# A change to a kernel

A Trainium2 kernel in raw Bass. Each change is traced through the code before it is run; then its result is given, and at the end why.

## The inputs

From the reference program:

~~~python
kernel_name = 'mk_recurrent_d1_jaxref_r8_7c90e2'
_drawn_inputs = setup_inputs
def setup_inputs(seed: int=0):
    np.random.seed(seed)
    _w = jnp.asarray
    def _L0_attn_setup():
        import jax, jax.numpy as jnp
        import numpy as np
        D_MODEL = 256
        NUM_HEADS = 16
        HEAD_DIM = D_MODEL // NUM_HEADS
        SCALE = HEAD_DIM ** (-0.5)
        ALPHA = 1.0
        key = jax.random.key(seed)
        ks = jax.random.split(key, 9)
        B, T = (2, 256)
        s = 0.02
        w = lambda k: jax.random.normal(k, (D_MODEL, D_MODEL), jnp.float32) * s
        b = lambda k: jax.random.normal(k, (D_MODEL,), jnp.float32) * s
        return {'x': jax.random.normal(ks[0], (B, T, D_MODEL), jnp.float32), 'q_w': w(ks[1]), 'q_b': b(ks[2]), 'k_w': w(ks[3]), 'k_b': b(ks[4]), 'v_w': w(ks[5]), 'v_b': b(ks[6]), 'o_w': w(ks[7]), 'o_b': b(ks[8])}
    _L0_attn_in = _L0_attn_setup()
    def _L0_ffn_setup():
        import jax, jax.numpy as jnp
        import numpy as np
        NUM_EXPERTS = 8
        HIDDEN = 256
        INTER = 256
        TOP_K = 2
        key = jax.random.key(seed)
        ks = jax.random.split(key, 7)
        hidden_states = jax.random.normal(ks[0], (4, 256, HIDDEN), dtype=jnp.float32)
        gate_w = jax.random.normal(ks[1], (HIDDEN, NUM_EXPERTS), dtype=jnp.float32) * 0.02
        fc1_w = jax.random.normal(ks[2], (NUM_EXPERTS, HIDDEN, INTER), dtype=jnp.float32) * 0.02
        fc1_b = jnp.zeros((NUM_EXPERTS, INTER), dtype=jnp.float32)
        fc2_w = jax.random.normal(ks[3], (NUM_EXPERTS, INTER, HIDDEN), dtype=jnp.float32) * 0.02
        fc2_b = jnp.zeros((NUM_EXPERTS, HIDDEN), dtype=jnp.float32)
        alpha = jax.random.normal(ks[4], (NUM_EXPERTS,), dtype=jnp.float32)
        return {'hidden_states': hidden_states, 'gate_w': gate_w, 'fc1_w': fc1_w, 'fc1_b': fc1_b, 'fc2_w': fc2_w, 'fc2_b': fc2_b, 'alpha': alpha}
    _L0_ffn_in = _L0_ffn_setup()
    _d = {'L0_attn_x': _L0_attn_in['x'], 'L0_attn_q_w': _L0_attn_in['q_w'], 'L0_attn_q_b': _L0_attn_in['q_b'], 'L0_attn_k_w': _L0_attn_in['k_w'], 'L0_attn_k_b': _L0_attn_in['k_b'], 'L0_attn_v_w': _L0_attn_in['v_w'], 'L0_attn_v_b': _L0_attn_in['v_b'], 'L0_attn_o_w': _L0_attn_in['o_w'], 'L0_attn_o_b': _L0_attn_in['o_b'], 'L0_ffn_gate_w': _L0_ffn_in['gate_w'], 'L0_ffn_fc1_w': _L0_ffn_in['fc1_w'], 'L0_ffn_fc1_b': _L0_ffn_in['fc1_b'], 'L0_ffn_fc2_w': _L0_ffn_in['fc2_w'], 'L0_ffn_fc2_b': _L0_ffn_in['fc2_b'], 'L0_ffn_alpha': _L0_ffn_in['alpha']}
    _x0 = _d['L0_attn_x']
    _d['L0_attn_x'] = jax.random.normal(jax.random.fold_in(jax.random.key(seed), 1), (4, 1024, 256), dtype=_x0.dtype)
    del _x0
    return _d
def setup_inputs(seed=0):
    import zlib
    import numpy as np
    out = dict(_drawn_inputs(seed))
    spreads = {'L0_ffn_fc1_b': (0.0, 0.8), 'L0_ffn_fc2_b': (0.0, 0.8)}
    factors = {'L0_attn_q_w': 8.0,
     'L0_attn_q_b': 8.0,
     'L0_attn_k_w': 8.0,
     'L0_attn_k_b': 8.0,
     'L0_attn_v_w': 8.0,
     'L0_attn_v_b': 8.0,
     'L0_attn_o_w': 8.0,
     'L0_attn_o_b': 8.0,
     'L0_ffn_gate_w': 8.0,
     'L0_ffn_fc1_w': 8.0,
     'L0_ffn_fc2_w': 8.0,
     'L0_ffn_alpha': 8.0}
    for name, (base, spread) in spreads.items():
        noise = np.random.default_rng([zlib.crc32(name.encode()), seed]).standard_normal(out[name].shape)
        drawn = base * np.exp(spread * noise) if base else spread * noise
        out[name] = jnp.asarray(drawn.astype(out[name].dtype))
    for name, factor in factors.items():
        out[name] = (out[name] * factor).astype(out[name].dtype)
    return out
~~~

## The kernel

This version passes the check below. Parts that the changes do not touch are left out, as marked.

~~~python
import concourse.bass as bass
from concourse import mybir
from contextlib import ExitStack
fp32 = mybir.dt.float32
bf16 = mybir.dt.bfloat16
f32r = mybir.dt.float32r
i32 = mybir.dt.int32
ALU = mybir.AluOpType
ACT = mybir.ActivationFunctionType
AX = mybir.AxisListType
P = 128
B, T, D = 4, 1024, 256
# ... lines 13 to 15 left out
KT = D // P
# ... lines 17 to 25 left out
K_PART = (0, 0, 1)
# ... lines 27 to 31 left out
SCORE_ROWS = DATA_ROWS + DECAY_ROWS
ALL_ROWS = SCORE_ROWS + NSPLIT
ROW_TILE = P // 2
SIDES_OF_ARRAY = 2
HP = HQ // SIDES_OF_ARRAY
assert ALL_ROWS <= ROW_TILE
HALF_P = P // 2
def pieces():
# ... lines 40 to 49 left out
    for groups, width in plan:
        for blocks in groups:
            for side in FIRST_SIDE:
                found.append((side, blocks, width))
    return found
FIRST_SIDE = (0, 1)
PIECES = pieces()
NP = len(PIECES)
def slices():
    whole = lambda jb, c: [[(jb, h, 0)] for h in range(HQ)]
    two = lambda jb, other, at_: [[(jb, h, 0), (other, h, at_)] for h in range(HQ)]
    shared = lambda jb: [[(jb, h, 0), (jb, h + SIDES_OF_ARRAY, BANK // 2)] for h in range(SIDES_OF_ARRAY)]
    plan = [(0, whole(0, 0)), (0, two(1, 3, 3 * P)), (0, shared(2))]
    plan += [(1, whole(jb, 1)) for jb in range(TB // 2 + 1)]
    plan += [(1, two(5, 7, 3 * P)), (1, shared(6))]
    return plan
GROUPS = slices()
NG = len(GROUPS)
HALVES = [(g, c, parts) for g, (c, units) in enumerate(GROUPS) for parts in units]
NU = len(HALVES)
END_OF = [sum(len(units) for _, units in GROUPS[:g + 1]) for g in range(NG)]
FIRST_OF_C = (0, [c for c, _ in GROUPS].index(1))
LAST_OF_C = (FIRST_OF_C[1] - 1, NG - 1)
NSLOT = 8
RING = 2 * NSLOT
def first_column(jb, c):
    return max(P * jb, c * BANK)
ITEMS_AFTER = (3, 1, 1, 1, 0, 0, 2, 2, 0, 1, 0, 2, 1, 1, 4, 0, 1, 0, 2, 1, 0, 2, 1, 0, 2, 1, 1, 1, 1, 2, 1, 0, 2, 0, 1, 1)
# ... lines 78 to 84 stand in the diff
BETWEEN_BATCHES = ((25, 27, 29), (NU + 5, NU + 6, NU + 8))
COUNTS_STEP = 22
MAXIMA_STEP = 26
PIECE_BANKS, SCORE_BANKS = 4, 3
LAST_BANKS = 6
OUT_BANK = 7
assert len(BATCH_AFTER) == len(ITEMS_BEFORE_BATCH) == NB and len(ITEMS_AFTER) == NU
SHARES_STEP = 27
COUNTS_AT = 20
ROUTE_FROM = 3
AHEAD = 14
AHEAD_OF_MAXIMA = 4
PACE = 2
STORE_BESIDE = 8
NLOAD = 2 * SIDES_OF_ARRAY * len(K_PART)
def stream(ahead, more=2):
# ... lines 101 to 103 left out
    return [item for item in items if item[1] <= more]
# ... lines 105 to 113 left out
LAST_ITEM = PRO + 1 + WIN * (NQ - 2) + len(stream(1, more=1))
# ... lines 115 to 128 left out
NORMALISE_BESIDE = {tile + n: (b, n) for b, tile in ((1, 12), (2, 31), (3, 50)) for n in range(A_PIECES)}
X_PAIRS_BESIDE = range(25, SLOTS, 3)
CT = BANK // P
CHUNKS = 2
assert CHUNKS * CT == TB
PLAIN = 1
HALF = CT // 2
TRANSPOSE_AT = (1, 2)
DECAYS_AT = (1, 4, 6)
assert len(DECAYS_AT) == AUG
WARMING = 16
AUG_AT = 16512
EXPERTS_AT = AUG_AT + 4 * 2 * AUG * HP * T
FIRST_BANK = (6, 3)
ZERO_TILES = E
KEY_WEIGHTS = ("wk", "kb")
# ... lines 145 to 151 stand in the diff
assert DEEP == PAIRS
AHEAD_OF_PRODUCT = 2
EARLY_FREE = 6
def skewed(stages, begin):
    for n in range(begin, SLOTS):
        for what, ahead in stages:
            if 0 <= n + ahead < SLOTS:
                what(n + ahead, (n + ahead) % STEP)
def first_item(q):
    return PRO + WIN * q + (q > 0)
def items_of(q):
    items = stream(1, more=NQ - 1 - q)
    return items[:COUNTS_AT] + [("counts", 0, 0)] + items[COUNTS_AT:] if q == 0 else items
def items_at(i, n):
    steps = 8 * CHUNKS * (B - PLAIN)
# ... lines 167 to 172 stand in the diff
    for m in range(AHEAD_OF_PRODUCT):
        ahead(m)
    for m in range(NT // 2):
        what(m)
        if m + AHEAD_OF_PRODUCT < NT // 2:
            ahead(m + AHEAD_OF_PRODUCT)
def attention_moe_kernel(nc, x, wqT, wkT, wvT, woT, qb, kb, vb, ob, gate, w1, b1, w2, b2, alpha,
                         ident_f, ident_b, mask_neg, mask_negT, before, k_rows, q_rows, numbers, empty_rows, out):
    x_t = x.rearrange("b (t p) d -> p (b t) d", p=P)
    out_t = out.rearrange("b (t p) d -> p (b t) d", p=P)
    ctx = ExitStack()
    with ctx:
        def sb(name, shape, dt=fp32):
            return ctx.enter_context(nc.sbuf_tensor(name, shape, dt))
        def sem(name):
            return ctx.enter_context(nc.semaphore(name))
# ... lines 189 to 219 left out
        key_rows = sb("key_rows", [P, 3 * HALF_P], bf16)
        query_rows = sb("query_rows", [P, 3 * HALF_P], bf16)
        key_mask = sb("key_mask", [P, HALF_P], bf16)
        query_mask = sb("query_mask", [P, HALF_P], bf16)
# ... lines 224 to 247 left out
        parts = [cut_parts()]
        last_parts = at[0]
        parts += [cut_parts()]
# ... lines 251 to 317 left out
        sums = sb("sums", [P, B, P])
        mxa = sb("mxa", [P, HQ, TB + TB // 2])
        msplit = sb("msplit", [P, NSPLIT * TB * HQ])
        mT = sb("mT", [NSPLIT * TB * HQ, P])
        veps = sb("veps", [P, CT])
        std = sb("std", [P, CT])
        rstd = sb("rstd", [P, CHUNKS, CT])
        shift = sb("shift", [P, CHUNKS, CT])
        ps = ctx.enter_context(nc.psum_tensor("ps", [P, 8 * BANK], fp32))
        def bank(n, k=1):
            return ps[:, n * BANK:(n + k) * BANK]
        def piece_bank(base, i):
            return bank((base + i) % PIECE_BANKS)
        def score_bank(q, i):
            return bank(i % LAST_BANKS) if is_last(q) else bank(PIECE_BANKS + i % SCORE_BANKS)
        def prob_slot(q, i):
# ... lines 334 to 347 stand in the diff
        passed = sem("passed")
        gap_ready = sem("gap_ready"); gexp_ready = sem("gexp_ready")
        picked = sem("picked"); counts_out = sem("counts_out"); shares_ready = sem("shares_ready")
        route_step = sem("route_step"); summed = sem("summed"); bases_ready = sem("bases_ready"); routed = sem("routed")
        zeros_set = sem("zeros_set"); pads_ready = sem("pads_ready"); xs_zero = sem("xs_zero")
        rows_ready = sem("rows_ready"); x_moved = sem("x_moved"); scattered = sem("scattered")
        row_taken = sem("row_taken")
        moe_w_in = sem("moe_w_in")
        ones_set = sem("ones_set"); vq_ready = sem("vq_ready")
        aug_in = [sem(f"aug_in{n}") for n in range(AUG)]
        piece_done = sem("piece_done"); piece_used = sem("piece_used")
        m_split = sem("m_split"); mT_ready = sem("mT_ready"); m_in = sem("m_in")
        s_done = sem("s_done"); exp_done = sem("exp_done")
        pv_done = sem("pv_done"); o_out = sem("o_out")
        o_stored = [sem(f"o_stored{c}") for c in range(2)]; sums_in = sem("sums_in"); inverse_ready = sem("inverse_ready")
        inverse_out = sem("inverse_out"); inverse_in = sem("inverse_in"); a_normed = sem("a_normed")
        xg_in = [sem(f"xg_in{n}") for n in range(CH)]
        t1_done = sem("t1_done"); xgT_out = sem("xgT_out"); l1_done = sem("l1_done"); h_out = sem("h_out")
        g_done = sem("g_done"); w1_ready = sem("w1_ready"); l2_done = sem("l2_done")
        y_out = sem("y_out"); y_stored = [sem(f"y_stored{n}") for n in range(STEP)]
        x_all_in = sem("x_all_in"); a_in = [sem(f"a_in{b}") for b in range(B)]
        ya_in = [sem(f"ya_in{n}") for n in range(DEEP_Y)]
# ... lines 370 to 376 stand in the diff
        at_num += NT
        is_ahead = num_sb[:, at_num:at_num + E * E].rearrange("p (e f) -> p e f", e=E)
        at_num += E * E
        tile_index = num_sb[:, at_num:at_num + SLOTS]
        at_num += SLOTS
        y_row_f = num_sb[:, at_num:at_num + 2 * NT]
        at_num += 2 * NT
        assert at_num == numbers.shape[1]
        def spread(ap, n):
            return bass.AP(ap.tensor, ap.offset, [list(x) for x in ap.ap] + [[0, n]])
        def over(ap, n):
            return bass.AP(ap.tensor, ap.offset, [list(ap.ap[0]), [0, n]] + [list(x) for x in ap.ap[1:]])
        def many_zeros(n):
            return bass.AP(zeros.tensor, zeros.offset, [list(zeros.ap[0]), [0, n], [1, D]])
        best, first, second, gap, gexp, where, norm, low = col
        block = ctx.enter_context(nc.Block())
        @block.sync
        def _(sp):
            for c in range(CHUNKS):
                sp.sem_inc(parts_out[c], 16 * 4)
                sp.sem_inc(xn_out[c], 16)
            def load_masks():
# ... lines 399 to 408 stand in the diff
            sp.dma_start(idf[:, :], ident_f).then_inc(ident_in, 16)
            loads = {"wk": (wk_sb[:, :, :], weights(wkT)), "wq": (wq_sb[:, :, :], weights(wqT)),
                     "qb": (qb_sb[:, :], qb), "kb": (kb_sb[:, :], kb), "vb": (vb_sb[:, :], vb),
                     "wv": (wvg_sb[:, :, 0:D], weights(wvT)), "gate": (wvg_sb[:, :, D:D + E], weights(gate)),
                     "before": (before_sb[:, :], before),
                     "num": (num_sb[:, :], numbers), "alpha": (alpha_sb[:, :], alpha),
                     "wo": (wo_sb[:, :, :], weights(woT)), "ob": (ob_sb[:, :], ob)}
            for name in KEY_WEIGHTS:
                sp.dma_start(*loads[name]).then_inc(key_in, 16)
            for name in WEIGHTS:
                sp.dma_start(*loads[name]).then_inc(weights_in, 16)
            sp.dma_start(xb[1], x_t[:, CT:CHUNKS * CT, :]).then_inc(x_second, 16)
            def store_normalised(i, b, c):
                sp.wait_ge(xn_ready, i + 1)
                sp.wait_ge(xn_half, 1)
                sp.dma_start(xn_t[:, bass.ds(TB * b + CT * c, CT), :], xnb[c]).then_inc(xn_out[c], 16)
            def chunk(b, c, more):
                i = CHUNKS * b + c
                if more == 0:
                    load_maxima(0, 0)
                for n, (side, m) in enumerate(SIDES):
# ... lines 430 to 447 stand in the diff
            def load_rows(q, n, g):
                part, side, of_array = g // (2 * SIDES_OF_ARRAY), g // SIDES_OF_ARRAY % 2, g % SIDES_OF_ARRAY
                aug, src, parts_ = ((k_aug, k_parts, K_PART), (q_aug, q_parts, Q_PART))[side]
                first = ROW_TILE * of_array + HD * part
                heads = src[parts_[part], bass.ts(q, QF), :].rearrange("(j r d) t -> r d j t", r=SIDES_OF_ARRAY, d=HD)
                sp.dma_start(aug[n][first:first + HD, :, :].bitcast(fp32), heads[of_array]).then_inc(aug_in[n], 16)
            def load_maxima(q, n):
                sp.wait_ge(mT_ready, q + 1)
                for s in range(NSPLIT):
                    for side in range(SIDES_OF_ARRAY):
                        row, count = ROW_TILE * side + SCORE_ROWS + s, HP * TB
                        dst = k_aug[n][row:row + 1, :, :].bitcast(fp32)
                        first = (SIDES_OF_ARRAY * s + side) * count
                        sp.dma_start(dst.rearrange("o h (t i) -> o (h t) i", t=TB), mT[first:first + count, :]
                                     ).then_inc(m_in, 16)
            def store_head(q, c, h):
# ... lines 464 to 480 left out
                sp.wait_ge(inverse_ready, hi)
                sp.dma_start(of_batches(inv_dram, lo, hi), sums[:, lo:hi, :]).then_inc(inverse_out, 16)
            def load_inverses(n, b, first, count):
                sp.wait_ge(inverse_out, 16 * n + 16)
                if b > 0:
                    sp.wait_ge(a_normed, b)
                per = P // HD
                for g in range(first, first + count):
                    row = inv_dram[KT * per * b + g:KT * per * b + g + 1, :]
                    sp.dma_start(inverse[HD * g:HD * (g + 1), :, :],
                                 bass.AP(row.tensor, row.offset, [[0, HD], [per * T, KT], [1, T]])
                                 ).then_inc(inverse_in, 16)
            def load_a(b):
                sp.dma_start(a_all[:, b, :, :], a_f[:, b, :, :]).then_inc(a_in[b], 16)
            for b in range(B):
# ... lines 496 to 506 stand in the diff
                        sp.wait_ge(s_done, NU * q + 1 + PACE * g // 2)
                        load_rows(q + 2, (n + 2) % AUG, g)
                    if g == STORE_BESIDE and q > 0:
                        store_half(q - 1, 1)
                store_half(q, 0)
                if q + 1 < NQ:
                    load_maxima(q + 1, (n + 1) % AUG)
            window(0, 0)
            per = E // ROUNDS
            for q in range(1, FIRST_TAIL):
                window(q, q % AUG)
                t, r = (q - 1) // AUG, (q - 1) % AUG
                if r < per:
                    e = per * t + r
                    for dst, src in ((w1_sb, w1), (w2_sb, w2)):
# ... lines 522 to 549 left out
            for n in range(CH, SLOTS):
# ... lines 551 to 569 left out
                if n in X_PAIRS_BESIDE:
                    if n == X_PAIRS_BESIDE[0]:
                        sp.wait_ge(s_done, NU * NQ + 1)
# ... lines 573 to 589 left out
        def _(pool):
            nc.gpsimd.memset(zeros, 0.0).then_inc(zeros_set, 1)
            for rows in (key_rows, query_rows):
                nc.gpsimd.memset(rows[:, :], 0.0).then_inc(masks_clear, 1)
            pool.wait_ge(masks_clear, 2)
            for side in range(SIDES_OF_ARRAY):
                row = slice(ROW_TILE * side, ROW_TILE * side + 1)
                nc.gpsimd.memset(key_rows[row, 0:HALF_P], 1.0).then_inc(masks_set, 1)
                nc.gpsimd.memset(query_rows[row, P:P + HALF_P], 1.0).then_inc(masks_set, 1)
                nc.gpsimd.memset(key_mask[row, :], NEG).then_inc(masks_set, 1)
                nc.gpsimd.memset(query_mask[row, :], NEG).then_inc(masks_set, 1)
            pool.wait_ge(masks_set, 4 * SIDES_OF_ARRAY)
# ... lines 602 to 607 left out
            pool.wait_ge(xn_half, 1)
            load_x_chunk(CHUNKS)
            pool.wait_ge(weights_in, 16 * len(WEIGHTS))
            for n, (w, two) in enumerate(((wvg_sb, wvg_two), (wq_sb, wq_two))):
                pool.wait_ge(weights_high, n + 2)
                nc.gpsimd.tensor_tensor(two[1], w[:, :, :], two[0].bitcast(fp32), ALU.subtract).then_inc(weights_low, 1)
            def load_decays(n):
                for side in range(SIDES_OF_ARRAY):
                    row = ROW_TILE * side + DATA_ROWS
# ... lines 617 to 643 left out
            pool.wait_ge(consts_in, 16 * NCONST)
# ... lines 645 to 658 left out
            def total(dst, src):
                n = src.shape[-1]
                while n > 2:
                    half = (n + 1) // 2
                    after(nc.gpsimd.tensor_tensor(src[:, :, 0:n - half], src[:, :, 0:n - half], src[:, :, half:n],
                                                  ALU.add))
                    n = half
# ... lines 666 to 691 left out
            def clear_pads(e, q):
# ... lines 693 to 696 left out
                pool.wait_ge(exp_done, NU * q + PADS_STEP + SCORE_BANKS + 1)
# ... lines 698 to 712 left out
            def scatter(q, k):
# ... lines 714 to 719 left out
                for s in range(count):
                    pool.wait_ge(exp_done, NU * q + BETWEEN_BATCHES[k][s] + SCORE_BANKS + 1)
# ... lines 722 to 750 left out
        def _(act):
# ... lines 752 to 755 left out
                act.wait_ge(var_ready, i + 1)
                nc.scalar.activation(std[:, :], veps[:, :], ACT.Sqrt).then_inc(std_ready, 1)
            def take_transposed(i, c, k):
                act.wait_ge(xpose_done, 2 * i + k + 3)
                nc.scalar.activation(xnT_high[c][:, k, :], bank(6), ACT.Copy).then_inc(xT_ready, 1)
            def normalise_first():
                act.wait_ge(rstd_ready, 1)
                act.wait_ge(xn_out[0], 16)
                for t in range(HALF):
                    ins = nc.scalar.activation(xnb[0][:, t, :], xb[0][:, t, :], ACT.Identity,
                                               bias=shift[:, 0, t:t + 1], scale=rstd[:, 0, t:t + 1])
                ins.then_inc(xn_ready, 1)
            def take_values(i, b, c, t):
                act.wait_ge(v_done, 4 * i + t + 1)
                nc.scalar.activation(v_all[:, bass.ts(b, HQ), CT * c + t, :],
                                     bank(7)[:, 0:D].rearrange("p (g f) -> p g f", f=QF), ACT.Copy)
# ... lines 772 to 778 stand in the diff
                                         bias=(kbs_sb, qb_sb)[side][:, m:m + 1]).then_inc(first_done, 1)
                    if n in TRANSPOSE_AT and more > 0:
                        take_transposed(i + 1, 1 - c, TRANSPOSE_AT.index(n))
                    take_values(i, b, c, n)
                    if n == 0 and more == 1:
                        act.wait_ge(rstd_ready, CHUNKS * B)
                        nc.scalar.activation(std[:, :], veps[:, :], ACT.Exp)
                    if n == 1 and more > 1:
                        roots(i + 2)
            roots(0)
            normalise_first()
            act.wait_ge(key_in, 16 * len(KEY_WEIGHTS))
            nc.scalar.activation(wk_two[0], wk_sb[:, :, :], ACT.Identity, scale=SCALE).then_inc(weights_high, 1)
            take_transposed(0, 0, 0)
            act.wait_ge(weights_in, 16 * len(WEIGHTS))
            nc.scalar.activation(wvg_two[0], wvg_sb[:, :, :], ACT.Copy).then_inc(weights_high, 1)
            nc.scalar.activation(wq_two[0], wq_sb[:, :, :], ACT.Copy).then_inc(weights_high, 1)
            act.wait_ge(bias_ready, 1)
            roots(1)
# ... lines 798 to 804 stand in the diff
                act.wait_ge(pv_done, batches_done(q, LAST_OF_C[c]))
                nc.scalar.activation(oT[:, BANK * c:BANK * (c + 1)], bank(OUT_BANK), ACT.Copy).then_inc(o_out, 1)
# ... lines 807 to 813 stand in the diff
                    act.wait_ge(s_done, NU * q + i + 2)
                    nc.scalar.activation(prob_slot(q, i), score_bank(q, i), ACT.Exp).then_inc(exp_done, 1)
                    for c in range(2):
                        of = q + (i - EVACUATE[c]) // NU
                        if i == EVACUATE[c] % NU and 0 <= of and (of, c) < (NQ - 2, 1):
                            evacuate(of, c)
                    if i == SHARES_STEP and first:
                        act.wait_ge(gap_ready, 1)
                        nc.scalar.activation(gexp, gap, ACT.Exp).then_inc(gexp_ready, 1)
            window(0, first=True)
            for q in range(1, NQ):
                window(q)
            nc.scalar.activation(std[:, :], veps[:, :], ACT.Gelu)
            def x_evacuate(n, j):
                act.wait_ge(t1_done, n + 1 + CH)
                nc.scalar.activation(xgT[j % CH], bank(j % 2)[:, 0:D], ACT.Copy).then_inc(xgT_out, 1)
# ... lines 830 to 860 left out
        def _(dve):
# ... lines 862 to 864 left out
            def statistics(i, b, c):
                if i == 1:
                    dve.wait_ge(x_second, 16)
# ... lines 868 to 871 left out
                for t in range(CT):
                    if i == 0 and t % HALF == 0:
                        dve.wait_ge(x_half[t // HALF], 16)
# ... lines 875 to 893 left out
            def rest(i, c, n):
                side, m = SIDES[n]
                dve.wait_ge(first_done, 4 * i + n + 1)
                nc.vector.scalar_tensor_tensor(parts[c][n][:, 1, :].bitcast(f32r), bank(4 + n % 2),
                                               (kbs_sb, qb_sb)[side][:, m:m + 1], parts[c][n][:, 0, :],
                                               ALU.add, ALU.subtract).then_inc(proj_out, 1)
            def chunk(b, c, more, item=lambda n: None):
                i = CHUNKS * b + c
                for n in range(4):
                    item(2 * n)
                    rest(i, c, n)
                    if n in TRANSPOSE_AT and more > 0:
                        take_low(i + 1, 1 - c, TRANSPOSE_AT.index(n), bank(6))
                    item(2 * n + 1)
                    if n == 0 and more > 1:
                        statistics(i + 2, b + 1, c)
                    if n == 3 and more > 1:
# ... lines 911 to 913 left out
            def reduce_piece(s, banks, piece):
                dve.wait_ge(piece_done, s + 1)
                side, blocks, width = PIECES[piece]
# ... lines 917 to 919 left out
                if n == 1:
                    head = HP * side + blocks[0][2]
                    dst = mxa[:, head:head + 1, cols[0]]
                    src = src.rearrange("p (h j) -> p h j", h=1)
                elif cols[0] == cols[-1]:
                    dst = mxa[:, HP * side:HP * (side + 1), cols[0]]
                    src = src.rearrange("p (h j) -> p h j", h=HP)
                else:
                    step = cols[-1] - cols[0]
                    dst = mxa[:, HP * side:HP * (side + 1), cols[0]:cols[-1] + 1:step].rearrange("p h t -> p t h")
# ... lines 930 to 940 left out
            def take_maxima(q, s, banks):
                dve.wait_ge(piece_done, s + 1)
                if q > 0:
                    dve.wait_ge(m_in, 16 * NSPLIT * SIDES_OF_ARRAY * q)
# ... lines 945 to 973 left out
            ins.then_inc(xn_half, 1)
            dve.wait_ge(key_in, 16 * len(KEY_WEIGHTS))
            nc.vector.tensor_scalar(kbs_sb[:, :], kb_sb[:, :], SCALE, None, ALU.mult).then_inc(bias_ready, 1)
            dve.wait_ge(weights_high, 1)
            nc.vector.scalar_tensor_tensor(wk_two[1], wk_sb[:, :, :], SCALE, wk_two[0].bitcast(fp32),
                                           ALU.mult, ALU.subtract).then_inc(wk_low, 1)
            dve.wait_ge(xpose_done, 4)
            dve.wait_ge(xT_ready, 1)
            nc.vector.tensor_copy(xnT_high[0][:, 1, :], bank(FIRST_BANK[1])).then_inc(xT_ready, 1)
            for k in range(KT):
                take_low(0, 0, k, bank(FIRST_BANK[k]))
            statistics(1, 0, 1)
            inverse_roots(1, 1)
            for b in range(PLAIN):
                for c in range(CHUNKS):
                    chunk(b, c, (B - b) * CHUNKS - c - 1)
            ahead_of_windows = iter(list(enumerate(stream(0))))
            def next_items(i):
# ... lines 992 to 999 stand in the diff
                for c in range(CHUNKS):
                    chunk(b, c, (B - b) * CHUNKS - c - 1, next_items(CHUNKS * (b - PLAIN) + c))
            step = [0]
            def after(ins):
                step[0] += 1
                ins.then_inc(gate_step, 1)
            def settled():
                dve.wait_ge(gate_step, step[0])
            index = over(e_index, NT)
            def choose(values, top, chosen):
                after(nc.vector.tensor_reduce(top, values, AX.X, ALU.max))
                yield
                settled()
                after(nc.vector.tensor_tensor(gat[0], values, spread(top, E), ALU.is_lt))
                yield
# ... lines 1015 to 1083 left out
                settled()
                after(nc.vector.tensor_scalar(past, e_index, float(P), float(SLOTS * P), ALU.mult, ALU.add))
                yield
                settled()
                after(nc.vector.scalar_tensor_tensor(past, rows_of_all, 0.5, past, ALU.mult, ALU.add))
                yield
                settled()
                after(nc.vector.tensor_tensor(past, past, upto, ALU.mult))
                yield
                settled()
                after(nc.vector.tensor_tensor(pad_f, pad_f, past, ALU.max))
                yield
                settled()
                nc.vector.tensor_copy(pad_slot[:, :], pad_f).then_inc(pads_ready, 1)
            def follow(q, beside=iter(()), begin=0, every=1):
                for i, item in enumerate(items_of(q)):
# ... lines 1100 to 1105 stand in the diff
            for q in range(3, NQ - 1):
                follow(q)
            def evacuate(q, c):
                dve.wait_ge(o_stored[c], 16 * 2 * HQ * q)
                dve.wait_ge(pv_done, batches_done(q, LAST_OF_C[c]))
                nc.vector.tensor_copy(oT[:, BANK * c:BANK * (c + 1)], bank(OUT_BANK)).then_inc(o_out, 1)
            evacuate(NQ - 2, 1)
            evacuate(NQ - 1, 0)
            dve.wait_ge(sums_in, 16)
            for b in range(B - 1):
                invert_sums(b)
            def take_first_weights(n):
                e = dve.value_load(tile_expert[0:1, bass.ds(n, 1)], min_val=0, max_val=E - 1)
                nc.vector.tensor_copy(w1_now[n], w1_sb[:, bass.ds(e * KT, KT), :]).then_inc(w1_ready, 1)
            def x_evacuate_first(n):
                dve.wait_ge(t1_done, n + 1 + CH)
# ... lines 1122 to 1207 left out
        @block.tensor
        def _(pe):
            pe.sem_inc(xpose_done, 2)
            pe.sem_inc(s_done, 1)
            pe.sem_inc(t1_done, CH)
            def transposes(i, c, k):
                if i > 0:
                    pe.wait_ge(xT_low, 2 * i + k)
                else:
                    pe.wait_ge(xn_half, 1)
                pe.wait_ge(xn_ready, i + 1)
                for t in range(CT):
                    ins = nc.tensor.transpose(bank(6 if i > 0 else FIRST_BANK[k])[:, t * P:(t + 1) * P], xnb[c][:, t, k * P:(k + 1) * P], idf[:, :])
                ins.then_inc(xpose_done, 1)
            def project(i, c, n):
                side, m = SIDES[n]
# ... lines 1224 to 1229 stand in the diff
                            pe.wait_ge(wk_low, 1)
                        else:
                            pe.wait_ge(weights_low, 2)
                    if s == 2 and n == 0:
                        pe.wait_ge(xT_low, 2 * i + 2)
                    for k in range(KT):
                        ins = nc.tensor.matmul(bank(4 + n % 2), w[:, k, m * P:(m + 1) * P], xT[:, k, :],
                                               start=(s == 0 and k == 0), stop=(s == 2 and k == KT - 1))
                ins.then_inc(proj_done, 1)
            def values(i, c, t):
                pe.wait_ge(v_out, 4 * i + t)
                if i == 0 and t == 0:
                    pe.wait_ge(weights_low, 1)
                for s, (xT, w) in enumerate(((xnT_high[c], wvg_two[0]), (xnT_high[c], wvg_two[1]), (xnT_low[c], wvg_two[0]))):
                    for k in range(KT):
                        ins = nc.tensor.matmul(bank(7)[:, 0:D + E], xT[:, k, t * P:(t + 1) * P], w[:, k, :],
                                               start=(s == 0 and k == 0), stop=(s == 2 and k == KT - 1))
                ins.then_inc(v_done, 1)
            def chunk(b, c, more=B * CHUNKS, item=lambda n: None):
                i = CHUNKS * b + c
                for n in range(4):
                    project(i, c, n)
                    item(2 * n)
                    if n in TRANSPOSE_AT and more > 0:
# ... lines 1254 to 1259 left out
            pe.wait_ge(ident_in, 16)
            for k in range(KT):
                transposes(0, 0, k)
            for b in range(PLAIN):
                for c in range(CHUNKS):
                    chunk(b, c, (B - b) * CHUNKS - c - 1)
            def mask_blocks(rows, mask, later, sooner, out_, first, step, count):
                for half, stationary in enumerate((sooner, later)):
                    begin = first + HALF_P * half
                    cols = [list(out_.ap[0]), [step, count], [1, HALF_P]]
                    dst = bass.AP(out_.tensor, out_.offset + begin, cols)
                    ins = nc.tensor.matmul(dst, stationary[rows, :], over(mask[rows, :], count),
                                           start=False, stop=(half == 1))
                return ins
            def send_piece(n, s, banks, piece):
                side, blocks, width = PIECES[piece]
                rows = rows_of(side, SCORE_ROWS)
                diagonal = blocks[0][1] + width == P * (blocks[0][0] + 1)
                pe.wait_ge(piece_used, s + 1)
                for at_, (ib, lo, hp) in enumerate(blocks):
                    ins = nc.tensor.matmul(banks[:, at_ * width:(at_ + 1) * width],
                                           k_aug[n][rows, hp, ib * P:(ib + 1) * P],
                                           q_aug[n][rows, hp, lo:lo + width], start=(at_ == 0),
                                           stop=(at_ == len(blocks) - 1 and not diagonal))
                if diagonal:
                    ins = mask_blocks(rows_of(side, ROW_TILE), key_mask, key_rows[:, 0:P], key_rows[:, HALF_P:],
# ... lines 1286 to 1298 left out
            def send(q, n, s, banks, item):
# ... lines 1300 to 1304 left out
                else:
                    if piece == 0:
                        pe.wait_ge(aug_in[(n + d) % AUG], 192 * ((q + d) // AUG) + 192)
                        if q + d < AUG:
                            pe.wait_ge(decays_in[q + d], 16 * 2 * SIDES_OF_ARRAY)
                    send_piece((n + d) % AUG, s, banks, piece)
            def half_unit(q, n, i):
# ... lines 1312 to 1314 left out
                if not is_last(q):
                    pe.wait_ge(exp_done, NU * q + i + 1)
                elif i >= PIECE_BANKS:
                    pe.wait_ge(exp_done, NU * q + i + 1 + SCORE_BANKS - LAST_BANKS)
# ... lines 1319 to 1321 left out
                side = parts_[0][1] % SIDES_OF_ARRAY
                rows = rows_of(side, ALL_ROWS)
                diagonal = [col0 for jb, h, col0 in parts_ if P * jb >= c * BANK]
                for jb, h, col0 in parts_:
                    lo, hi = first_column(jb, c), (c + 1) * BANK
                    ins = nc.tensor.matmul(out_[:, col0:col0 + hi - lo],
                                           q_aug[n][rows, h // SIDES_OF_ARRAY, jb * P:(jb + 1) * P],
                                           k_aug[n][rows, h // SIDES_OF_ARRAY, lo:hi], start=(col0 == 0),
                                           stop=(col0 == parts_[-1][2] and not diagonal))
                if diagonal:
                    ins = mask_blocks(rows_of(side, ROW_TILE), query_mask, query_rows[:, 0:P], query_rows[:, HALF_P:],
# ... lines 1333 to 1344 left out
            def send_batch(q, n, b):
# ... lines 1346 to 1350 left out
                pe.wait_ge(exp_done, NU * q + END_OF[BATCHES[b][-1]] + SCORE_BANKS)
# ... lines 1352 to 1354 left out
            def window(q, n, base, items, first=False):
# ... lines 1356 to 1363 left out
                pe.wait_ge(m_in, 16 * NSPLIT * SIDES_OF_ARRAY * (q + 1))
                batch_after = LAST_BATCH_AFTER if is_last(q) else BATCH_AFTER
                for i in range(NU):
                    half_unit(q, n, i)
                    count = ITEMS_AFTER[i] + (first and i == COUNTS_STEP)
                    if i in batch_after:
                        b = batch_after.index(i)
                        send_items(ITEMS_BEFORE_BATCH[b])
                        send_batch(q, n, b)
                        send_items(count - ITEMS_BEFORE_BATCH[b])
                    elif NU + i in BATCH_AFTER and not first:
                        b = BATCH_AFTER.index(NU + i)
                        send_items(ITEMS_BEFORE_BATCH[b])
                        send_batch(q - 1, (n - 1) % AUG, b)
                        send_items(count - ITEMS_BEFORE_BATCH[b])
                    else:
                        send_items(count)
            ahead_of_windows = iter(list(enumerate(stream(0))))
            def next_items(i):
                def after_step(n):
# ... lines 1384 to 1390 stand in the diff
            for b in range(PLAIN, B):
# ... lines 1392 to 1397 stand in the diff
                pe.wait_ge(xg_in[j % CH], 16 * (n // CH) + 16)
                for k in range(KT):
                    ins = nc.tensor.transpose(bank(j % 2)[:, k * P:(k + 1) * P], xg[j % CH][:, k * P:(k + 1) * P],
                                              idf[:, :])
                ins.then_inc(t1_done, 1)
            chosen = {}
            def second_expert(n, j):
                chosen[2] = pe.value_load(tile_expert[0:1, bass.ds(n, 1)], min_val=0, max_val=E - 1)
            def hidden(n, j):
                pe.wait_ge(xgT_out, n + 3)
                pe.wait_ge(w1_ready, n + 1)
                pe.wait_ge(h_out, n + 1)
                for m in range(KT):
                    for k in range(KT):
                        ins = nc.tensor.matmul(bank(2 + j % 2)[:, m * P:(m + 1) * P],
                                               w1_now[j % 2][:, k, m * P:(m + 1) * P], xgT[j % CH][:, k * P:(k + 1) * P],
# ... lines 1414 to 1459 left out
def kernel(**inputs):
# ... lines 1461 to 1463 left out
    def rows(n, m):
# ... lines 1465 to 1480 left out
    numbers = np.concatenate([rows(shape_numbers, P), y_rows], axis=1)
    args = {
# ... lines 1483 to 1489 left out
        "vb": rows(block_("L0_attn_v_b"), P),
        "ob": rows(block_("L0_attn_o_b"), P),
# ... lines 1492 to 1496 left out
        "b2": rows(block_("L0_ffn_fc2_b"), P),
        "alpha": rows(block_("L0_ffn_alpha"), P),
        "ident_f": np.eye(P, dtype=np.float32),
        "ident_b": np.eye(P).astype(bf),
        "mask_neg": np.where(low, 0.0, NEG).astype(bf),
        "mask_negT": np.where(low.T, 0.0, NEG).astype(bf),
# ... lines 1503 to 1518 left out
~~~

## The check

Each version is built for the chip and then run in the instruction-level simulator with its race detector on. The run must end, and the outputs must be finite and agree with the reference within bounds. A version can fail by a data race, a semaphore race, a deadlock, NaN or inf, wrong values, a read of memory that it has not written, or a refusal by the build. The simulator fills memory that was never written with NaN and refuses most reads of bytes that still belong to an earlier tile.

## Change 1, to the kernel above

~~~diff
--- before.py
+++ after.py
@@ -78,7 +78,7 @@
 BATCHES = ((0,), (1, 2), (3,), (4,), (5,), (6,), (7,), (8,), (9,))
 NB = len(BATCHES)
 BATCH_AFTER = (9, 12, 16, 20, 24, 32, 34, NU + 1, NU + 4)
-LAST_BATCH_AFTER = (6, 11, 15, 19, 23, 27, 31, NU - 1)
+LAST_BATCH_AFTER = (7, 13, 18, 22, 26, 30, 33, NU - 1)
 ITEMS_BEFORE_BATCH = (1, 1, 1, 1, 1, 1, 3, 0, 0)
 EVACUATE = (12, NU + 6)
 BATCH_OF = {g: b for b, groups in enumerate(BATCHES) for g in groups}
@@ -145,7 +145,8 @@
 WEIGHTS = ("wq", "qb", "wv", "gate")
 CONSTS = ("later", "sooner", "ones_row", "ones_col")
 LATE_CONSTS = ("num", "before", "alpha", "wo", "ob", "vb")
-NCONST = SIDES_OF_ARRAY * len(CONSTS) + len(LATE_CONSTS)
+NMASK = SIDES_OF_ARRAY * len(CONSTS)
+NCONST = len(LATE_CONSTS)
 DEEP = 4
 DEEP_Y = 8
 PAIRS = TB // 2
@@ -167,6 +168,8 @@
     at = 8 * i + n
     count = lambda k: max(0, -(-(k - SKIP) * PRO // (steps - SKIP)))
     return count(at + 1) - count(at)
+def parts_stored(b):
+    return 16 * (4 * (b + 1) - 2 * (b > 0))
 def is_last(q):
     return isinstance(q, int) and q == NQ - 1
 def in_turn(ahead, what):
@@ -334,14 +337,14 @@
             return probs[(NU * q + i) % RING]
         def rows_of(side, count):
             return slice(ROW_TILE * side, ROW_TILE * side + count)
-        ident_in = sem("ident_in"); key_in = sem("key_in"); x_second = sem("x_second"); x_half = [sem(f"x_half{n}") for n in range(2)]; xn_half = sem("xn_half"); weights_in = sem("weights_in"); consts_in = sem("consts_in")
+        ident_in = sem("ident_in"); key_in = sem("key_in"); x_second = sem("x_second"); x_half = [sem(f"x_half{n}") for n in range(2)]; xn_half = sem("xn_half"); weights_in = sem("weights_in"); masks_in = sem("masks_in"); consts_in = sem("consts_in")
         bias_ready = sem("bias_ready")
         x_in = [sem(f"x_in{c}") for c in range(CHUNKS)]; rstd_ready = sem("rstd_ready")
         var_ready = sem("var_ready"); std_ready = sem("std_ready"); xn_ready = sem("xn_ready")
         xn_out = [sem(f"xn_out{c}") for c in range(CHUNKS)]
         weights_high = sem("weights_high"); wk_low = sem("wk_low"); weights_low = sem("weights_low"); xT_low = sem("xT_low"); xpose_done = sem("xpose_done"); xT_ready = sem("xT_ready")
         proj_done = sem("proj_done"); first_done = sem("first_done"); proj_out = sem("proj_out"); masks_clear = sem("masks_clear"); masks_set = sem("masks_set"); decays_in = [sem(f"decays_in{n}") for n in range(AUG)]
-        parts_out = [sem(f"parts_out{c}") for c in range(CHUNKS)]
+        parts_out = [sem(f"parts_out{c}") for c in range(CHUNKS)]; first_parts_out = [sem(f"first_parts_out{c}") for c in range(CHUNKS)]
         v_done = sem("v_done"); v_out = sem("v_out")
         ln_step = sem("ln_step"); gate_step = sem("gate_step")
         m_step = sem("m_step")
@@ -370,7 +373,7 @@
         vb_turned = sem("vb_turned"); vb_out = sem("vb_out"); vb_done = sem("vb_done"); ob_step = sem("ob_step"); ob_split = sem("ob_split"); s_proj = sem("s_proj"); y_scaled = sem("y_scaled")
         gsum_done = sem("gsum_done"); silu_done = sem("silu_done"); sg_done = sem("sg_done")
         fin_done = sem("fin_done"); stored = sem("stored")
-        SIDES = [(side, m) for side in range(2) for m in range(KT)]
+        SIDES = [(side, m) for m in range(KT) for side in range(2)]
         e_index = num_sb[:, 0:E]
         at_num = E
         multiples = num_sb[:, at_num:at_num + NT]
@@ -399,10 +402,10 @@
                 sp.wait_ge(masks_clear, 2)
                 for side in range(SIDES_OF_ARRAY):
                     rows = slice(ROW_TILE * side + 1, ROW_TILE * (side + 1))
-                    sp.dma_start(key_mask[rows, :], mask_neg[0:HALF_P - 1, 0:HALF_P]).then_inc(consts_in, 16)
-                    sp.dma_start(query_mask[rows, :], mask_negT[1:HALF_P, 0:HALF_P]).then_inc(consts_in, 16)
-                    sp.dma_start(key_rows[rows, HALF_P:P], ident_b[0:HALF_P - 1, 0:HALF_P]).then_inc(consts_in, 16)
-                    sp.dma_start(query_rows[rows, HALF_P:P], ident_b[1:HALF_P, 0:HALF_P]).then_inc(consts_in, 16)
+                    sp.dma_start(key_mask[rows, :], mask_neg[0:HALF_P - 1, 0:HALF_P]).then_inc(masks_in, 16)
+                    sp.dma_start(query_mask[rows, :], mask_negT[1:HALF_P, 0:HALF_P]).then_inc(masks_in, 16)
+                    sp.dma_start(key_rows[rows, HALF_P:P], ident_b[0:HALF_P - 1, 0:HALF_P]).then_inc(masks_in, 16)
+                    sp.dma_start(query_rows[rows, HALF_P:P], ident_b[1:HALF_P, 0:HALF_P]).then_inc(masks_in, 16)
             weights = lambda w: w.rearrange("(k p) n -> p k n", p=P)
             for n in range(2):
                 sp.dma_start(xb[0][:, HALF * n:HALF * (n + 1), :], x_t[:, HALF * n:HALF * (n + 1), :]).then_inc(x_half[n], 16)
@@ -430,18 +433,20 @@
                     sp.wait_ge(proj_out, 4 * i + n + 3)
                     dst = (k_parts, q_parts)[side]
                     sp.dma_start(dst[:, bass.ds(b * D + m * P, P), c * BANK:(c + 1) * BANK].rearrange("s p t -> p s t"),
-                                 parts[c][n]).then_inc(parts_out[c], 16)
-                    if b == PLAIN and c == 0 and n < 2:
-                        if n == 0:
-                            for half in range(CHUNKS):
-                                sp.wait_ge(parts_out[half], 16 * 4 * (PLAIN + 1))
-                        for g in range(NLOAD // 2 * n, NLOAD // 2 * (n + 1)):
-                            load_rows(0, 0, g)
-                    if n == (1 if b == PLAIN and c == 0 else 0) and more > 0:
+                                 parts[c][n]).then_inc(first_parts_out[c] if b == 0 and m == 0 else parts_out[c], 16)
+                    if n == 0 and more > 0:
                         store_normalised(i + 1, b + c, 1 - c)
                     if b in (PLAIN + 1, PLAIN + 2) and c == 0:
+                        if b == PLAIN + 2 and n == 0:
+                            for half in range(CHUNKS):
+                                sp.wait_ge(parts_out[half], parts_stored(1))
                         for g in range(NLOAD // 4 * n, NLOAD // 4 * (n + 1)):
                             load_rows(b - PLAIN, b - PLAIN, g)
+                if b == 0 and c == 1:
+                    for half in range(CHUNKS):
+                        sp.wait_ge(first_parts_out[half], 16 * 2)
+                    for g in range(NLOAD):
+                        load_rows(0, 0, g)
             sp.wait_ge(xn_ready, 1)
             sp.wait_ge(xn_half, 1)
             store_normalised(0, 0, 0)
@@ -496,11 +501,12 @@
                 for c in range(CHUNKS):
                     chunk(b, c, (B - b) * CHUNKS - c - 1)
                     if b == 0 and c == 0:
+                        load_masks()
+                    if b == PLAIN + 1 and c == 1:
                         for name in LATE_CONSTS:
                             sp.dma_start(*loads[name]).then_inc(consts_in, 16)
-                        load_masks()
             for c in range(CHUNKS):
-                sp.wait_ge(parts_out[c], 16 * 4 * (B + 1))
+                sp.wait_ge(parts_out[c], parts_stored(B))
             def window(q, n):
                 for g in range(NLOAD):
                     if 0 < q < NQ - 2:
@@ -772,7 +778,9 @@
                 nc.scalar.activation(logits[:, TB * b + CT * c + t, :], bank(7)[:, D:D + E], ACT.Copy).then_inc(v_out, 1)
             def chunk(b, c, more):
                 i = CHUNKS * b + c
-                act.wait_ge(parts_out[c], 64 * b + 64)
+                act.wait_ge(parts_out[c], parts_stored(b))
+                if b == 1:
+                    act.wait_ge(first_parts_out[c], 16 * 2)
                 for n, (side, m) in enumerate(SIDES):
                     act.wait_ge(proj_done, 4 * i + n + 1)
                     nc.scalar.activation(parts[c][n][:, 0, :].bitcast(f32r), bank(4 + n % 2), ACT.Identity,
@@ -798,7 +806,7 @@
             for b in range(B):
                 for c in range(CHUNKS):
                     chunk(b, c, (B - b) * CHUNKS - c - 1)
-            act.wait_ge(parts_out[0], 16 * 4 * (B + 1))
+            act.wait_ge(parts_out[0], parts_stored(B))
             def evacuate(q, c):
                 if q > 0:
                     act.wait_ge(o_stored[c], 16 * 2 * HQ * q)
@@ -807,7 +815,7 @@
             def window(q, first=False):
                 for i in range(NU):
                     if first and i == RING // 2:
-                        act.wait_ge(parts_out[1], 16 * 4 * (B + 1))
+                        act.wait_ge(parts_out[1], parts_stored(B))
                     before_ = NU * q + i - RING
                     if before_ >= 0 and (i == 0 or HALVES[before_ % NU][0] != HALVES[(before_ - 1) % NU][0]):
                         act.wait_ge(pv_done, batches_done(before_ // NU, HALVES[before_ % NU][0]))
@@ -992,8 +1000,6 @@
                 def after_step(n):
                     for _ in range(items_at(i, n)):
                         s, item = next(ahead_of_windows)
-                        if s == 0:
-                            dve.wait_ge(consts_in, 16 * NCONST)
                         follow_item(0, 0, s, item)
                 return after_step
             for b in range(PLAIN, B):
@@ -1100,6 +1106,7 @@
                     if i >= begin and (i - begin) % every == 0:
                         next(beside, None)
                     follow_item(q, first_item(q), i, item)
+            dve.wait_ge(consts_in, 16 * NCONST)
             follow(0, choose_experts(), ROUTE_FROM)
             follow(1, place_bases(), every=2)
             follow(2, place_tiles(), every=2)
@@ -1224,6 +1231,8 @@
                 pe.wait_ge(xT_ready, 2 * i + 2)
                 pe.wait_ge(proj_out, 4 * i + n + 1)
                 weights = (wk_two, wq_two)[side]
+                if i == 0 and m == 0 and side == 1:
+                    pe.wait_ge(weights_high, 3)
                 for s, (w, xT) in enumerate(((weights[0], xnT_high[c]), (weights[1], xnT_high[c]), (weights[0], xnT_low[c]))):
                     if s == 1 and i == 0 and m == 0:
                         if side == 0:
@@ -1384,7 +1393,7 @@
                     for _ in range(items_at(i, n)):
                         s, item = next(ahead_of_windows)
                         if s == 0:
-                            pe.wait_ge(consts_in, 16 * NCONST)
+                            pe.wait_ge(masks_in, 16 * NMASK)
                             pe.wait_ge(masks_set, 4 * SIDES_OF_ARRAY)
                         send(0, 0, s, piece_bank(s, 0), item)
                 return after_step
@@ -1392,6 +1401,7 @@
                 for c in range(CHUNKS):
                     chunk(b, c, (B - b) * CHUNKS - c - 1, next_items(CHUNKS * (b - PLAIN) + c))
             pe.wait_ge(ones_set, AUG)
+            pe.wait_ge(consts_in, 16 * NCONST)
             for q in range(NQ):
                 window(q, q % AUG, first_item(q), items_of(q), first=q == 0)
             def x_transpose(n, j):
~~~

### Trace

1. The hunks, in order.
 - `LAST_BATCH_AFTER` moves the value products of the last window later.
 - `NCONST` becomes 6 and `NMASK` is 8. `parts_stored(b)` is a new formula.
 - New semaphores are `masks_in` and `first_parts_out[0..1]`.
 - `SIDES` becomes (0,0),(1,0),(0,1),(1,1), which affects `parts[c][n]` and banks 4/5.
 - The mask DMAs now count on `masks_in`.
 - Batch 0 stores with m=0 count on `first_parts_out[c]`. `load_rows(0,0,·)` moves to the end of SP's chunk (0,1). A wait is added before `load_rows(2,2,·)`. `store_normalised` moves to n=0.
 - The late constants load after chunk (2,1).
 - ACT's waits use `parts_stored` and add `first_parts_out`.
 - DVE's `consts_in` wait moves to before `follow(0,...)`.
 - PE gains `weights_high` 3, waits `masks_in` at item 0, and waits `consts_in` before the windows.

2. `LAST_BATCH_AFTER`. HALVES per group are 4,4,2 for c=0 and 4,4,4,4,4,4,2 for c=1, so NU=36 and `END_OF` is 4,8,10,14,18,22,26,30,34,36. The batch ends are 4,10,14,18,22,26,30,34,36. Units sent by each position are 8,14,19,23,27,31,34,36, each at least the end of its batch. The eighth is 36 against 34, and the ninth batch has no position in either version. `send_batch` therefore never needs an exponential of an unsent score.

3. Can the later positions stall the 16-slot probability ring? ACT's unit 16 needs batch 0, sent after PE unit 7. ACT's unit 20 needs batch 1, sent after 13. Unit 26 needs batch 2, after 18; unit 30 needs batch 3, after 22; unit 34 needs batch 4, after 26. With six banks, PE unit j needs only exponential j-6, so unit 26 needs exponential 20. Every arrow points backwards, and there is no cycle.

4. Collisions in the last window: the previous window's late batches are at i=1 and i=4, and neither is in the new tuple. At i=33 the code calls `send_items(3)` and then `send_items(0-3)`. The old tuple did the same at i=31, where `ITEMS_AFTER[31]` is also 0. The last window's stream has `more=0`; the printed lines do not show `send_items`, but the argument pair is identical. This raises no new case.

5. `SIDES`. PE, ACT, DVE and SP all index the one list, so `parts[c][n]`, bias, bank `4 + n % 2` and DRAM destination stay matched. Project n=1 of chunk 0 now reads `wq_two[0]`, which earlier came at n=2. Is that written? ACT increments `weights_high` for wk, then wvg, then wq, so 3 means wq is complete. PE now has `pe.wait_ge(weights_high, 3)` for i=0, m=0, side=1. The low half is guarded at s=1 by `weights_low` 2, which Pool posts after both subtractions.

6. Does that wait close a loop? ACT produces all three high halves before its chunk 0, needing only `weights_in` and `take_transposed(0,0,0)`. Pool needs `xn_half`, the weights and `weights_high` 3. None needs PE's n=1. For n=1, ACT's bias `qb_sb` is covered by ACT's `weights_in` wait, and DVE reads it after `first_done`, which follows that wait. Safe.

7. `parts_out` counts. SP first adds 64. Batch 0 adds 2×16 for m=1, reaching 96; batches 1 to 3 add 64 each: 160, 224, 288. `parts_stored` gives 64, 96, 160, 224 for b=0..3 and 16·(20-2)=288 for B. `first_parts_out[c]` receives exactly 32. All match.

8. Can different increments satisfy one of these waits? The Trainium skill warns that a partial DMA count does not say which transfer landed. Here batch 1 stores of side c come only after ACT's chunk (1,c) passed both 96 and `first_parts_out[c]` 32, so every earlier store has landed in full. SP's wait for 96 at b=3 is reached after ACT chunk (2,·), which waited for 160 on both halves. The counts are unambiguous.

9. `load_rows(0,0)` moved early. With D=256, HD=16, the rearranges give HQ=4 and QF=64. Window 0 reads DRAM rows 0..63, window 1 rows 64..127, window 2 rows 128..191. The first two lie in batch 0, m=0, over all T. SP waits `first_parts_out` at 32 for both halves, then issues g=0..11, 12×16=192 on `aug_in[0]`, which is PE's expected count. The m=1 stores still in flight touch rows 128..255, disjoint from these reads.

10. Window 1 loads at b=2 on the same SP queue, after that wait. Window 2 needs m=1 rows; the wait for `parts_stored(1)`=96 stands at b=3, n=0, before g=0..2. The SBUF layout of the aug buffers is left out, so possible aliasing is not printed. The old load ran at batch 1 while the chunk buffers were already cycling, so only a one-time staging buffer could matter. The weight staging is consumed in chunk 0, which precedes this load through `proj_out`.

11. ACT reuse of `parts[c][n]` in batch 1: it now waits 96 and 32, covering all four stores of that half. DVE's second write follows ACT's `first_done`. The later reuse at the windows waits 288 on each half. Closed.

12. Masks. `load_masks` runs after SP chunk (0,0): 4 DMAs × 2 sides = 8, so 128 = 16·NMASK. PE waits that and `masks_set` before its first ahead item at s=0; all later mask products follow on PE. The other readers of the mask tiles shown are PE's alone.

13. Late constants. Six DMAs on `consts_in`, waited at 96 by Pool, DVE and PE. DVE lost its wait inside `next_items`; those items are `reduce_piece`, `split_maxima` and `take_maxima`, working on PSUM, `mxa`, `msplit` and `mT`, with no constant in the printed lines. DVE waits before `choose_experts`, the first printed reader of `num_sb`. PE waits before the windows.

14. Could Pool's wait deadlock, since SP now issues these after chunk (2,1)? SP needs chunk 5 projected, hence x chunks and decays loaded by Pool. The wait stands after the `load_decays` definition and the left-out lines 617 to 643, and is followed by routing helpers. The loop of chunk loads is not printed, so its position before the wait cannot be confirmed. The printed lines show nothing needed by chunk 5 after it.

15. SP's `store_normalised` at n=0 in chunk (1,0) only restores the order used in other chunks; its waits are on Pool and DVE work that does not depend on that SP position. Three extra semaphores leave the printed set below the 256 on the core, of which some are reserved.

16. Weighing: no certain fault was found. The riskiest new access is the early read of batch 0's rows, closed by `sp.wait_ge(first_parts_out[half], 16 * 2)`; next is Q weights at n=1, closed by `pe.wait_ge(weights_high, 3)`. The remaining doubt is Pool's unseen ordering before its constants wait. The forecast is a pass.

Verdict before the run: it passes the check (chance of passing: 83 in 100).

### Result

The version passed the check. It also gave the right result on a Trainium2 chip.

## Why change 1 passed

A near version failed with a data race:

~~~text
RaceCondition: Single-core race (core 0)
READ(split_room_53) without proper synchronization with prior op WRITE(split_room_53) which is Activation instruction #7, but this READ is only synchronized with Activation instructions through #6.
Prior Instruction I-2430 : ACT Activation out=[dt.float32r@split_room_53_set+1024:[[8192, 128], [1, 512]]] in=[dt.float32@wq_sb_set:[[512, 128], [1, 512]], 0, 1, 0] func=ActivationFunctionType.Copy  update:S[weights_high]++1
[cut]
~~~

From that version to this one:

~~~diff
--- before.py
+++ after.py
@@ -1232,4 +1232,6 @@
                 pe.wait_ge(proj_out, 4 * i + n + 1)
                 weights = (wk_two, wq_two)[side]
+                if i == 0 and m == 0 and side == 1:
+                    pe.wait_ge(weights_high, 3)
                 for s, (w, xT) in enumerate(((weights[0], xnT_high[c]), (weights[1], xnT_high[c]), (weights[0], xnT_low[c]))):
                     if s == 1 and i == 0 and m == 0:
~~~

The place where the change could most easily break is the new order of `SIDES`. It now runs (0,0), (1,0), (0,1), (1,1), so PE's second projection of chunk 0 reads `wq_two[0]`, which previously was not read until the third. ACT writes that buffer with its last high-half copy, `nc.scalar.activation(wq_two[0], wq_sb[:, :, :], ACT.Copy).then_inc(weights_high, 1)`, the third increment of `weights_high`.

PE's wait on `weights_low` 2 in that projection stands only at `s == 1`, after the `s == 0` products have already read `weights[0]`. The added `pe.wait_ge(weights_high, 3)` under `i == 0 and m == 0 and side == 1` comes before the product loop and orders the read after the write.

The near version lacks only those two lines. Its message names the unordered write: an ACT Copy from `wq_sb_set` into `split_room_53`, updating `weights_high`, ACT instruction #7, while the read was synchronized only through #6. The reader is cut from the message; it is likely PE's first product with `wq_two[0]`. The deciding rule, that engines are ordered only by semaphores, is in the Trainium skill's big-picture page, and the message applies it.

The early `load_rows(0, 0, g)` is kept right by `sp.wait_ge(first_parts_out[half], 16 * 2)`.

The trace in hindsight. The forecast was right. Step 5 decided it: it asked who writes `wq_two[0]` before the moved read and closed on the exact line whose absence made the near version race. One detail is false: step 6 says that ACT's high halves need only `weights_in` and `take_transposed(0,0,0)`, but ACT also waits there for `key_in`, and before that for `var_ready` and `rstd_ready`. None of these needs PE's n=1, so the step's conclusion stands. Recounted: batch ends 4, 10, 14, 18, 22, 26, 30, 34, 36; `parts_out` totals 96, 160, 224, 288; 12 × 16 = 192 on `aug_in[0]`; 8 mask DMAs and 6 late constants.

Steps 4, 10, 13 and 14 leaned partly on left-out lines: `send_items`, the layout of the aug buffers, the tail of the maxima code, and Pool's order before its `consts_in` wait. The pass settles those doubts for the simulator, and the correct result on the chip shows no hang there.

To carry over. When a change reorders a shared list of work items, check for each operand now read earlier that a wait which covers its writer, directly or through another engine, stands before the first read, not merely before a later pass of the same loop.
